# A change to a kernel

A Trainium2 kernel in raw Bass. Each change is traced through the code before it is run; then its result is given, and at the end why.

## The inputs

From the reference program:

~~~python
kernel_name = 'mk_sandwich_d1_jaxref_r8_35c113'
~~~

The reference program's inputs, by name, type and shape:

~~~text
L0_attn_x: float32 [2, 1024, 128]
L0_attn_Wq: float32 [128, 128]
L0_attn_bq: float32 [128]
L0_attn_Wk: float32 [128, 128]
L0_attn_bk: float32 [128]
L0_attn_Wv: float32 [128, 128]
L0_attn_bv: float32 [128]
L0_attn_Wo: float32 [128, 128]
L0_attn_bo: float32 [128]
L0_ffn_Wqkv: float32 [6, 128, 3072]
L0_ffn_q_scale: float32 [6, 64]
L0_ffn_k_scale: float32 [6, 64]
L0_ffn_Wo: float32 [6, 1024, 128]
L0_ffn_ln_g: float32 [6, 128]
L0_ffn_ln_b: float32 [6, 128]
L0_ffn_W1: float32 [6, 128, 682]
L0_ffn_b1: float32 [6, 682]
L0_ffn_W2: float32 [6, 341, 128]
L0_ffn_b2: float32 [6, 128]
~~~

## The kernel

This version passes the check below. Parts that the changes do not touch are left out, as marked.

~~~python
import concourse.bass as bass
from concourse import mybir
from concourse.alu_op_type import AluOpType as ALU
from contextlib import ExitStack
F32 = mybir.dt.float32
BF16 = mybir.dt.bfloat16
I32 = mybir.dt.int32
F32R = mybir.dt.float32r
ACT = mybir.ActivationFunctionType
AX = mybir.AxisListType
P = 128
B, N = 2, 1024
TOK = B * N
TILES = TOK // P
TPB = TILES // B
CH = 512
CHUNKS = TOK // CH
CPB = CHUNKS // B
DEPTH, HEADS, HD, WIN = 6, 16, 64, 32
INNER = HEADS * HD
PAIRS = HEADS // 2
HALF = INNER // 2
FF = 341
FB = 114
FBLK = [(0, 114), (114, 114), (228, 113)]
NW = P // WIN
LA_HD = 8
LA_EPS, LN_EPS, L2_EPS = 1e-6, 1e-5, 1e-12
RSQRT_BITS = 1597463007.0
TQ_BANK, TK_BANK, V_BANK, O_BANK, Y_BANK = (2, 3), (3, 6), (7, 3), (7, 2), 6
def tcol(t):
    return t * P + t // TPB + 1
def ccol(c):
    return c * CH + c // CPB + 1
def program(nc, x, Wq, bq, Wk, bk, Wv, bv, Wo, bo, Wqkv, q_scale, k_scale, Wo6, ln_g, ln_b,
            W1, b1, W2, b2, c_mats, c_rot, c_mask, out):
    ctx = ExitStack()
    with ctx:
        def sb(name, shape, dt=F32):
            return ctx.enter_context(nc.sbuf_tensor(name, shape, dt))
        def sem(name):
            return ctx.enter_context(nc.semaphore(name))
        seeded = []
        def cnt(name):
            seeded.append(sem(name))
            return seeded[-1]
        def cnt2(name):
            return [cnt(f"{name}{i}") for i in range(2)]
# ... lines 49 to 67 left out
        w1 = sb("w1", [P, 2 * FF])
        w2 = sb("w2", [FB, 3, P])
        lng = sb("lng", [P, 1])
        lnb = sb("lnb", [P, 1])
        b1a = sb("b1a", [FB, 3])
        b1g = sb("b1g", [FB, 3])
        b2c = sb("b2c", [P, 1])
        xs = sb("xs", [P, 2, P])
        x_hl = sb("x_hl", [P, 2, 2, P], F32R)
        xsv = sb("xsv", [P, 2, 2, P], F32R)
        sq = sb("sq", [P, 2, 2 * HALF])
        rotA = sb("rotA", [P, 2, 2, 2 * HALF])
        rotB = sb("rotB", [P, 2, 2 * HALF])
        nsq = sb("nsq", [P, 2, HEADS])
        nrm = sb("nrm", [P, 2, HEADS])
        nhalf = sb("nhalf", [P, 2, HEADS])
        rinv = sb("rinv", [P, 2, HEADS])
        rq = sb("rq", [P, 2, 2, 8])
        qT = sb("qT", [P, PAIRS, P])
        kT = sb("kT", [P, PAIRS, WIN + P])
        V = sb("V", [P, 2, INNER])
        prob = sb("prob", [P, 2, HEADS, 2 * WIN])
        mx = sb("mx", [P, HEADS])
        mxn = sb("mxn", [P, HEADS])
        ssum = sb("ssum", [P, HEADS])
        rsum = sb("rsum", [P, HEADS])
        PT = sb("PT", [P, 2, HEADS, P])
        PTp = sb("PTp", [P, 2, HEADS, 2 * WIN])
        oT = sb("oT", [P, PAIRS, P])
        ln_sqb = sb("ln_sqb", [P, CH])
        ln_xcb = sb("ln_xcb", [P, CH])
        ln_ve = sb("ln_ve", [P, 4])
        ln_r = sb("ln_r", [P, 4])
        l4_ve = sb("l4_ve", [P, TILES])
        l4_r = sb("l4_r", [P, TILES])
        xsf = sb("xsf", [P, CH])
        xn = sb("xn", [P, 2, CH])
        gl = sb("gl", [FB, 2, CH])
        hm = rotA[0:FB].rearrange("p t h n -> p t (h n)")[:, :, 0:3 * CH].rearrange("p t (m n) -> p t m n", m=3)
        ps = ctx.enter_context(nc.psum_tensor("ps", [P, 8, CH], F32))
        w_raw = [rotB[:, 0], rotB[:, 1], sq[:, 0]]
        wnat, wT = wo[:, 0:4, :], wo[:, 4:8, :]
        bq_c, bo_c = rsum[:, 0:1], rsum[:, 1:2]
        bkv = sb("bkv", [P, 2, P])
        x_rows = rot_tab[:].rearrange("p a b n -> p (a b n)").rearrange("p (c i f) -> p c i f", c=CHUNKS, i=4)
        centred = V[:].rearrange("p a (b n) -> p (a b) n", b=2)
        normed = rotA[:, 0].rearrange("p a (b n) -> p (a b) n", b=2)
        phiQ = rotA[:, 1].rearrange("p a (b n) -> p (a b) n", b=2)
        ysb = normed
        squares = [ln_sqb[:], xsf[:]]
        relu_q, min_q = xn, sq[:, 1].rearrange("p (b n) -> p b n", b=2)
        relu_k, min_k = (prob[:, i].rearrange("p a n -> p (a n)").rearrange("p (b n) -> p b n", b=2) for i in range(2))
        kz = qT[:].rearrange("p a n -> p (a n)").rearrange("p (b n) -> p b n", b=2)
        phiK = oT[:].rearrange("p a n -> p (a n)").rearrange("p (b n) -> p b n", b=2)
        Vo = rot_tab[:].rearrange("p a b n -> p (a b n)")[:, 0:8 * 130].rearrange("p (b i n) -> p b i n", b=2, i=4)
        rden = xmid[:, 1:1 + 2 * CH].rearrange("p (b n) -> p b n", b=2)
        bd = xmid[:, 2 + 2 * CH:2 + 2 * CH + 4 * P].rearrange("p (b s n) -> p b s n", b=2, s=2)
        att = xn
        s_const, s_bias, s_wla, s_x, s_out = map(sem, ["s_const", "s_bias", "s_wla", "s_x", "s_out"])
        s_wattn, s_wffn = sem("s_wattn"), sem("s_wffn")
        s_init = sem("s_init")
        init_v, init_p = sem("init_v"), sem("init_p")
        wT_done, wT_copied, xT_done, xT_copied = map(sem, ["wT_done", "wT_copied", "xT_done", "xT_copied"])
        l4_cen, l4_sq, l4_var, l4_eps, l4_pow, l4_bc, l4_out = map(
            sem, ["l4_cen", "l4_sq", "l4_var", "l4_eps", "l4_pow", "l4_bc", "l4_out"])
        la_q, la_qmin, la_qexp, la_phiq, la_kv, la_kb, la_v, la_kmin, la_kexp, la_phik = map(
            sem, ["la_q", "la_qmin", "la_qexp", "la_phiq", "la_kv", "la_kb", "la_v", "la_kmin", "la_kexp", "la_phik"])
        la_sum, la_bd, la_den, la_eps, la_rden, la_att, la_y, la_ysb, la_x1 = map(
            sem, ["la_sum", "la_bd", "la_den", "la_eps", "la_rden", "la_att", "la_y", "la_ysb", "la_x1"])
        fin_add, fin_T, fin_copied = map(sem, ["fin_add", "fin_T", "fin_copied"])
        ln_cen, ln_sq, ln_var, ln_eps, ln_pow, ln_bc, ln_mul, ln_out = map(
            cnt, ["ln_cen", "ln_sq", "ln_var", "ln_eps", "ln_pow", "ln_bc", "ln_mul", "ln_out"])
        tab_done = cnt("tab_done")
        xs_done, xhi_done, xlo_done, xsv_done, whi_done, wlo_done = map(
            cnt, ["xs_done", "xhi_done", "xlo_done", "xsv_done", "whi_done", "wlo_done"])
        qk_done, sq_done, prod_done = map(cnt2, ["qk_done", "sq_done", "prod_done"])
# ... lines 144 to 157 left out
        def _(sp):
# ... lines 159 to 174 left out
            with sp.Fori(0, DEPTH) as l:
                sp.wait_ge(v_done[1], l * TILES + 1)
                for i in range(3):
                    sp.dma_start(w_raw[i], Wqkv[bass.ds(l, 1), :, i * INNER:(i + 1) * INNER]
                                 .rearrange("a p n -> (a p) n")).then_inc(s_wattn, 16)
                sp.wait_ge(tab_done, l + 1)
                for qk, s in ((0, q_scale), (1, k_scale)):
                    row = s[bass.ds(l, 1), :].rearrange("a d -> (a d)")
# ... lines 183 to 192 left out
                b1l = b1[bass.ds(l, 1), :].rearrange("a n -> (a n)")
                sp.dma_start(w2[:, 0:2, :], w2l[0:228, :].rearrange("(m k) n -> k m n", m=2)).then_inc(s_wffn, 16)
                sp.dma_start(w2[0:113, 2, :], w2l[228:341, :]).then_inc(s_wffn, 16)
                for dst, o in ((b1a, 0), (b1g, FF)):
                    sp.dma_start(dst[:, 0:2], b1l[o:o + 228].rearrange("(m k) -> k m", m=2),
                                 allow_slow_non_contiguous=True).then_inc(s_wffn, 16)
# ... lines 199 to 206 left out
        N_WATTN, N_WFFN = 10 * 16, 10 * 16
        @block.gpsimd
        def _(pool):
# ... lines 210 to 217 left out
            def ln(n):
                pool.wait_ge(ln_eps, n + 2)
                gp.tensor_tensor(ln_r[:], ln_ve[:], minus_half[:, 0:4], ALU.pow).then_inc(ln_pow, 1)
            def ln4(k):
                pool.wait_ge(l4_eps, k + 1)
                gp.tensor_tensor(l4_r[:], l4_ve[:], minus_half[:], ALU.pow).then_inc(l4_pow, 1)
# ... lines 224 to 231 left out
            def add(l, t, p, h):
                pool.wait_ge(prod_done[h], l * TILES + t + 2)
                gp.tensor_tensor(rotA[:, p, h, :], rotA[:, p, h, :], rotB[:, h, :], ALU.add).then_inc(add_done[h], 1)
            def newton_step(l, t, it):
                done = (l * TILES + t) * 9 + 3 * it + 1
                pool.wait_ge(newton_y, (l * TILES + t) * 3 + it + 1)
                gp.tensor_tensor(newt_z[:], rinv[:], rinv[:], ALU.mult).then_inc(newton, 1)
                pool.wait_ge(newton, done + 1)
                gp.tensor_tensor(newt_u[:], newt_z[:], nhalf[:], ALU.mult).then_inc(newton, 1)
                pool.wait_ge(newton, done + 2)
                gp.tensor_tensor(newt_z[:], newt_u[:], one_half[:], ALU.add).then_inc(newton, 1)
                pool.wait_ge(newton, done + 3)
                gp.tensor_tensor(rinv[:], newt_z[:], rinv[:], ALU.mult).then_inc(newton_y, 1)
            def scale_k(l, t, p):
                pool.wait_ge(newton_y, (l * TILES + t) * 3 + 4)
                kk = rotA[:, p, :, HALF:].rearrange("p h (a d) -> p h a d", d=HD)
                gp.tensor_tensor(kk, kk, rinv[:, :, 8:16].unsqueeze(3).broadcast_to([P, 2, 8, HD]),
                                 ALU.mult).then_inc(kmul_done, 1)
                gp.tensor_scalar(rq[:, p, :, :], rinv[:, :, 0:8], 8.0, None, ALU.mult).then_inc(r_done, 1)
            def normalise(l, t, p):
                pool.wait_ge(rs_done, l * TILES + t + 2)
                gp.tensor_tensor(prob[:, p], prob[:, p], rsum[:].unsqueeze(2).broadcast_to([P, HEADS, 2 * WIN]),
                                 ALU.mult).then_inc(norm_done, 1)
            def weights_low(l, i):
                pool.wait_ge(whi_done, 3 * l + i + 2)
                part = slice(i * INNER, (i + 1) * INNER)
                gp.tensor_tensor(w_lo[:, part], w_raw[i], w_hi[:, part].bitcast(F32), ALU.subtract).then_inc(wlo_done, 1)
            def x_low(l, t, p):
                pool.wait_ge(xhi_done, l * TILES + t + 2)
                gp.tensor_tensor(x_hl[:, p, 1, :], xs[:, p, :], x_hl[:, p, 0, :].bitcast(F32), ALU.subtract).then_inc(xlo_done, 1)
            def slot(l, s, p, qk, av, more=True):
                if qk:
                    add(l, s, p, 0)
                if av:
                    normalise(l, s - 2, p)
                if more:
                    x_low(l, s + 1, 1 - p)
                if qk:
                    add(l, s, p, 1)
                    pool.wait_ge(guess_done, l * TILES + s + 2)
                    newton_step(l, s, 0)
                    newton_step(l, s, 1)
                    newton_step(l, s, 2)
                    scale_k(l, s, p)
            def tables(l):
                pool.wait_ge(s_wattn, l * N_WATTN + N_WATTN)
                pool.wait_ge(prod_done[1], l * TILES + 1)
                for part in range(2):
                    ins = gp.tensor_tensor(rot_tab[:, :, part, :], rot_base[:, :, part, :],
                                           scales[:, part, :].unsqueeze(1).broadcast_to([P, TPB, P]), ALU.mult)
                ins.then_inc(tab_done, 1)
            def layer(l, more):
                slot(l, 1, 1, True, False)
                with pool.Fori(0, TILES // 2 - 2) as j:
                    for p in range(2):
                        slot(l, 2 * j + 2 + p, p, True, True)
                slot(l, TILES - 2, 0, True, True)
                slot(l, TILES - 1, 1, True, True, False)
                slot(l, TILES, 0, False, True, False)
                slot(l, TILES + 1, 1, False, True, False)
                for c in range(CHUNKS):
                    ln(l * CHUNKS + c)
                    if more and c == CHUNKS - 2:
                        weights_low(l + 1, 0)
                        weights_low(l + 1, 1)
                if more:
                    weights_low(l + 1, 2)
                    x_low(l + 1, 0, 0)
                    tables(l + 1)
                    slot(l + 1, 0, 0, True, False)
            ln4(1)
            for i in range(3):
                weights_low(0, i)
            pool.wait_ge(s_const, 48)
            tables(0)
            ln4(2)
            x_low(0, 0, 0)
            slot(0, 0, 0, True, False)
            with pool.Fori(0, DEPTH - 1) as l:
                layer(l, True)
            layer(DEPTH - 1, False)
            ln4(3)
        @block.scalar
        def _(act):
            ac = nc.scalar
            def ln(n):
                act.wait_ge(ln_cen, n + 2)
                act.wait_ge(ln_out, n + 1)
                ac.activation(ln_xcb[:], ps[:, 0, :], ACT.Copy)
                ac.activation(ln_sqb[:], ps[:, 0, :], ACT.Square).then_inc(ln_sq, 1)
            act.wait_ge(s_bias, 64)
            def ln4(k):
                for c in range(CHUNKS):
                    act.wait_ge(l4_cen, 4 * k + c + 1)
                    if k:
                        act.wait_ge(l4_out, 4 * k)
                    if c >= 2:
                        act.wait_ge(l4_var, 4 * k + c - 1)
                    ac.activation(centred[:, c], ps[:, c % 2, :], ACT.Copy)
                    ac.activation(squares[c % 2], ps[:, c % 2, :], ACT.Square).then_inc(l4_sq, 1)
            ln4(0)
            for c in range(CHUNKS):
                act.wait_ge(la_q, c + 1)
                act.wait_ge(la_qmin, c + 1)
# ... lines 336 to 348 left out
            def sq_unit(l, t, h):
                act.wait_ge(qk_done[h], l * TILES + t + 2)
                act.wait_ge(nrm_done[h], l * TILES + t + 1)
                ac.activation(sq[:, h, :], ps[:, 0:2, :].rearrange("p a n -> p (a n)"), ACT.Square).then_inc(sq_done[h], 1)
            def evac_tq(l, t, h):
                act.wait_ge(tq_done[h], l * TILES + t + 2)
                act.wait_ge(s_done, l * TILES + t + 1)
                ac.activation(qT[:, 4 * h:4 * h + 4, :], ps[:, TQ_BANK[h], :].rearrange("p (a n) -> p a n", a=4),
                              ACT.Copy).then_inc(tq_evac[h], 1)
            def evac_tk(l, t, h):
                act.wait_ge(kprev, l * TILES + t + 1)
                act.wait_ge(tk_done[h], l * TILES + t + 2)
                ac.activation(kT[:, 4 * h:4 * h + 4, WIN:], ps[:, TK_BANK[h], :].rearrange("p (a n) -> p a n", a=4),
                              ACT.Copy).then_inc(tk_evac[h], 1)
            def evac_v(l, t, p, h):
                act.wait_ge(v_done[h], l * TILES + t + 2)
                act.wait_ge(av_done[1], l * TILES + t + 1)
                ac.activation(V[:, p, h * HALF:(h + 1) * HALF], ps[:, V_BANK[h], :], ACT.Copy).then_inc(v_evac[h], 1)
            def evac_o(l, t, h):
                act.wait_ge(av_done[h], l * TILES + t + 2)
                act.wait_ge(y_done, l * TILES + t + 1)
                ac.activation(oT[:, 4 * h:4 * h + 4, :], ps[:, O_BANK[h], :].rearrange("p (a n) -> p a n", a=4),
                              ACT.Copy).then_inc(o_evac[h], 1)
            def exps(l, t, p, e):
                if e == 0:
                    act.wait_ge(mxn_done, l * TILES + t + 2)
                for a in range(PAIRS):
                    hh, ae = a // 4, 2 * (a % 4) + e
                    i = e * PAIRS + a
                    ins = ac.activation(prob[:, p, i, :], ps[:, 4 + e, a * 64:a * 64 + 64], ACT.Exp,
                                        bias=mxn[:, i:i + 1], scale=rq[:, p, hh, ae:ae + 1])
                if e:
                    ins.then_inc(exp_done, 1)
            def keep_window(l, t):
                ac.activation(kT[:, :, 0:WIN], kT[:, :, P:P + WIN], ACT.Copy,
                              scale=keep[:, bass.ds(t + 1, 1)]).then_inc(kprev, 1)
            def weights_high(l, i):
                act.wait_ge(s_wattn, l * N_WATTN + N_WATTN)
                part = slice(i * INNER, (i + 1) * INNER)
                ac.activation(w_hi[:, part], w_raw[i], ACT.Copy).then_inc(whi_done, 1)
            def x_high(l, t, p):
                act.wait_ge(xs_done, l * TILES + t + 2)
                if not (isinstance(t, int) and t == 0):
                    act.wait_ge(qk_done[1], l * TILES + t)
                    act.wait_ge(xsv_done, l * TILES + t)
                ac.activation(x_hl[:, p, 0, :], xs[:, p, :], ACT.Copy).then_inc(xhi_done, 1)
            def copy_xs(l, t, p):
                act.wait_ge(xlo_done, l * TILES + t + 2)
                if not (isinstance(t, int) and t < 2):
                    act.wait_ge(v_done[1], l * TILES + t)
                ac.activation(xsv[:, p], x_hl[:, p].bitcast(F32), ACT.Copy).then_inc(xsv_done, 1)
            def slot(l, s, p, score, av, o, qk=True, qk_next=True, norm=None):
                if norm is not None:
                    ln(l * CHUNKS + norm)
                if qk:
                    sq_unit(l, s, 1)
                if score:
                    evac_tk(l, s - 1, 0)
                    evac_tk(l, s - 1, 1)
                    copy_xs(l, s - 1, 1 - p)
                if o:
                    evac_o(l, s - 3, 0)
                if qk_next:
                    x_high(l, s + 1, 1 - p)
                if o:
                    evac_o(l, s - 3, 1)
                if score:
                    exps(l, s - 1, 1 - p, 0)
                if qk_next:
                    sq_unit(l, s + 1, 0)
                if av:
                    evac_v(l, s - 2, p, 0)
                    evac_v(l, s - 2, p, 1)
                if score:
                    exps(l, s - 1, 1 - p, 1)
                    keep_window(l, s - 1)
                if qk:
                    evac_tq(l, s, 0)
                    evac_tq(l, s, 1)
            ln4(1)
            for i in range(3):
                weights_high(0, i)
            ln4(2)
            act.wait_ge(init_p, 3)
            act.wait_ge(init_v, 5)
            def layer(l, more):
                slot(l, 1, 1, True, False, False)
                slot(l, 2, 0, True, True, False)
                with act.Fori(0, TILES // 2 - 2) as j:
                    for i in range(2):
                        slot(l, 2 * j + 3 + i, 1 - i, True, True, True)
                slot(l, TILES - 1, 1, True, True, True, True, False)
                slot(l, TILES, 0, True, True, True, False, False)
                slot(l, TILES + 1, 1, False, True, True, False, False, 0)
                slot(l, TILES + 2, 0, False, False, True, False, False, 1)
                act.wait_ge(s_wffn, l * N_WFFN + N_WFFN)
                for c in range(CHUNKS):
                    if 0 < c < CHUNKS - 1:
                        ln(l * CHUNKS + c + 1)
                    if more and c == CHUNKS - 1:
                        x_high(l + 1, 0, 0)
                    for m, (_, fb) in enumerate(FBLK):
                        k = 3 * c + m
                        act.wait_ge(h_done, l * 12 + k + 2)
                        if k >= 2:
                            act.wait_ge(hm_done, l * 12 + k)
                        ac.activation(gl[0:fb, k % 2, :], ps[0:fb, 5 + k % 2, :], ACT.Gelu,
                                      bias=b1g[0:fb, m:m + 1]).then_inc(gl_done, 1)
                        if more and c == 1:
                            weights_high(l + 1, m)
                        if more and c == CHUNKS - 1 and m == 0:
                            sq_unit(l + 1, 0, 0)
                if more:
                    slot(l + 1, 0, 0, False, False, False)
            x_high(0, 0, 0)
            sq_unit(0, 0, 0)
            slot(0, 0, 0, False, False, False)
            with act.Fori(0, DEPTH - 1) as l:
                layer(l, True)
            layer(DEPTH - 1, False)
            ln4(3)
            for c in range(CHUNKS):
                act.wait_ge(fin_T, c + 1)
                ac.activation(x_rows[:, c], ps[:, c, :].rearrange("p (i f) -> p i f", i=4), ACT.Copy).then_inc(fin_copied, 1)
        @block.vector
        def _(dve):
            ve = nc.vector
            dve.wait_ge(s_const, 48)
            ve.tensor_copy(ident_b[:], ident)
            ve.tensor_copy(mask[:], mask_f[:, 1:2, :].broadcast_to([P, TILES, HD])).then_inc(init_v, 1)
            dve.wait_ge(init_v, 1)
            ve.tensor_copy(mask[:, 0:TILES:TPB, :], mask_f[:, 0:1, :].broadcast_to([P, B, HD])).then_inc(init_v, 1)
            ve.memset(keep[:], 1.0)
            ve.memset(xin[:], 0.0).then_inc(init_v, 1)
            ve.memset(xmid[:], 0.0).then_inc(init_v, 1)
            dve.wait_ge(init_v, 4)
            ve.memset(keep[:, 0:TILES + 1:TPB], 0.0).then_inc(init_v, 1)
            def ln_a(n):
                dve.wait_ge(ln_var, n + 2)
                ve.tensor_scalar(ln_ve[:], ps[:, 1, 0:4], LN_EPS, None, ALU.add).then_inc(ln_eps, 1)
            def ln_b(n, dst):
                dve.wait_ge(ln_bc, n + 2)
                ve.tensor_tensor(dst, ps[:, 1, :], ln_xcb[:], ALU.mult).then_inc(ln_mul, 1)
                dve.wait_ge(ln_mul, n + 2)
                ve.tensor_scalar(dst, dst, lng[:], lnb[:], ALU.mult, ALU.add).then_inc(ln_out, 1)
            def eps4(k):
                dve.wait_ge(l4_var, 4 * k + 4)
                ve.tensor_scalar(l4_ve[:], ps[:, 2, 0:TILES], LN_EPS, None, ALU.add).then_inc(l4_eps, 1)
            def norm4(k, c, dst):
                dve.wait_ge(l4_bc, 4 * k + c + 1)
                ve.tensor_tensor(dst, ps[:, 4 + c, :], centred[:, c], ALU.mult).then_inc(l4_out, 1)
            for c in range(CHUNKS):
                dve.wait_ge(xT_done, c + 1)
                ve.tensor_copy(x1[:, c * CH:(c + 1) * CH], ps[:, 4 + c, :]).then_inc(xT_copied, 1)
            dve.wait_ge(wT_done, 1)
            ve.tensor_copy(wT, ps[:, 3, :].rearrange("p (a n) -> p a n", a=4)).then_inc(wT_copied, 1)
# ... lines 505 to 529 left out
            def block_diagonal(b):
                dve.wait_ge(la_sum, CPB * (b + 1))
                ve.tensor_tensor(bd[:, b, 0], ps[:, 6 + b, 0:P], blocks, ALU.mult)
                ve.tensor_scalar(bd[:, b, 1], blocks, ps[:, 6 + b, P:P + 1], None, ALU.mult).then_inc(la_bd, 1)
# ... lines 534 to 549 left out
            for c in range(CHUNKS):
# ... lines 551 to 553 left out
                dve.wait_ge(l4_out, 4 + c + 1)
                xc = x1[:, c * CH:(c + 1) * CH]
                ve.tensor_tensor(xc, xc, xn[:, c % 2], ALU.add).then_inc(la_x1, 1)
            eps4(2)
            for c in range(CHUNKS):
                norm4(2, c, xin[:, ccol(c):ccol(c) + CH])
            dve.wait_ge(l4_out, 12)
            def shift(dst, src, col, width):
                ve.tensor_copy(dst[0:64, :], src[0:64, bass.ds(col, width)])
                return ve.tensor_copy(dst[64:P, :], src[64:P, bass.ds(col - 1, width)])
            def products(l, t, p, h):
                dve.wait_ge(sq_done[h], l * TILES + t + 2)
                if not (isinstance(t, int) and t == 0):
                    dve.wait_ge(tk_done[h], l * TILES + t)
                dve.wait_ge(add_done[h], l * TILES + t + 1)
                tab = rot_tab[:, bass.ds(t % TPB, 1), :, :].rearrange("p a s n -> p (a s) n")
                qk = ps[:, 0:2, :].rearrange("p a (h d) -> p a h d", d=HD)
                ve.tensor_tensor(rotA[:, p, h, :].rearrange("p (a h d) -> p a h d", a=2, d=HD), qk,
                                 tab[:, 0, :].rearrange("p (a d) -> p a d", a=2).unsqueeze(2).broadcast_to([P, 2, 8, HD]),
                                 ALU.mult)
                swapped = ps[:, 0:2, :].rearrange("p a (h x f) -> p (a h) x f", x=2, f=32)[:, :, ::-1, :]
                ve.tensor_tensor(rotB[:, h, :].rearrange("p (a h d) -> p a h d", a=2, d=HD), swapped,
                                 tab[:, 1, :].rearrange("p (a d) -> p a d", a=2).unsqueeze(2).broadcast_to([P, 2, 8, HD]),
                                 ALU.mult).then_inc(prod_done[h], 1)
            def square_sums(h):
                ve.tensor_reduce(nrm[:, h, :], sq[:, h, :].rearrange("p (a d) -> p a d", d=HD), AX.X,
                                 ALU.add).then_inc(nrm_done[h], 1)
            def guess(l, t):
                dve.wait_ge(nrm_done[1], l * TILES + t + 2)
                dve.wait_ge(r_done, l * TILES + t + 1)
                ve.tensor_scalar(nsq[:], nrm[:], L2_EPS * L2_EPS, None, ALU.max).then_inc(nsq_done, 1)
                dve.wait_ge(nsq_done, l * TILES + t + 2)
                ve.tensor_scalar(nhalf[:], nsq[:], -0.5, None, ALU.mult)
                ve.tensor_scalar(rinv[:].bitcast(I32), nsq[:].bitcast(I32), -0.5, RSQRT_BITS,
                                 ALU.mult, ALU.add).then_inc(guess_done, 1)
            def sums(l, t, p):
                dve.wait_ge(exp_done, l * TILES + t + 2)
                ve.tensor_reduce(ssum[:], prob[:, p], AX.X, ALU.add).then_inc(sum_done, 1)
                dve.wait_ge(sum_done, l * TILES + t + 2)
                ve.reciprocal(rsum[:], ssum[:]).then_inc(rs_done, 1)
            def build_xs(l, t, p):
                if not (isinstance(t, int) and t == 0):
                    dve.wait_ge(xlo_done, l * TILES + t)
                shift(xs[:, p, :], xin, tcol(t), P).then_inc(xs_done, 1)
            def spread(l, t, p, windows=range(NW)):
                if 0 in windows:
                    dve.wait_ge(norm_done, l * TILES + t + 2)
                    if not (isinstance(t, int) and t == 0):
                        dve.wait_ge(av_done[1], l * TILES + t)
                for w in windows:
# ... lines 604 to 611 left out
            def maxima(l, t, p):
                dve.wait_ge(s_done, l * TILES + t + 2)
                ve.tensor_reduce(mx[:], ps[:, 4:6, :].rearrange("p e (a n) -> p (e a) n", n=2 * WIN), AX.X,
                                 ALU.max).then_inc(mx_done, 1)
                dve.wait_ge(mx_done, l * TILES + t + 2)
                dve.wait_ge(r_done, l * TILES + t + 2)
                ve.scalar_tensor_tensor(mxn[:].rearrange("p (e h a) -> p e h a", e=2, h=2),
                                        mx[:].rearrange("p (e h a) -> p e h a", e=2, h=2), -1.0,
                                        rq[:, p, :, :].rearrange("p h (a e) -> p e h a", e=2),
                                        ALU.mult, ALU.mult).then_inc(mxn_done, 1)
            def residual(l, t):
                dve.wait_ge(y_done, l * TILES + t + 2)
                col = tcol(t)
                ve.tensor_tensor(xmid[:, bass.ds(col, P)], ps[:, Y_BANK, 0:P], xin[:, bass.ds(col, P)],
                                 ALU.add).then_inc(xmid_done, 1)
            def ffn_out(l, c):
                dve.wait_ge(f_done, l * CHUNKS + c + 2)
                col = ccol(c)
                ve.scalar_tensor_tensor(xin[:, col:col + CH], ps[:, 7, :], b2c[:], xmid[:, col:col + CH],
                                        ALU.add, ALU.add).then_inc(xout_done, 1)
            def shift_chunk(l, c):
                if c:
                    dve.wait_ge(ln_cen, l * CHUNKS + c + 1)
                shift(xsf, xmid, ccol(c), CH).then_inc(xsf_done, 1)
            def slot(l, s, p, qk, score, av, y, more):
                if qk:
                    products(l, s, p, 0)
                if y:
                    residual(l, s - 4)
                if qk:
                    square_sums(0)
                if more:
                    build_xs(l, s + 1, 1 - p)
                if av:
                    sums(l, s - 2, p)
                if qk:
                    products(l, s, p, 1)
                    square_sums(1)
                    guess(l, s)
                if av:
                    spread(l, s - 2, p, range(0, 1))
                if score:
                    maxima(l, s - 1, 1 - p)
                if av:
                    spread(l, s - 2, p, range(1, NW))
            def layer(l, more):
                slot(l, 1, 1, True, True, False, False, True)
                slot(l, 2, 0, True, True, True, False, True)
                slot(l, 3, 1, True, True, True, False, True)
                with dve.Fori(0, TILES // 2 - 3) as j:
                    for p in range(2):
                        slot(l, 2 * j + 4 + p, p, True, True, True, True, True)
                slot(l, TILES - 2, 0, True, True, True, True, True)
                slot(l, TILES - 1, 1, True, True, True, True, False)
                n = l * CHUNKS
                dve.wait_ge(s_wffn, l * N_WFFN + N_WFFN)
                dve.wait_ge(xmid_done, l * TILES + CH // P + 1)
                shift_chunk(l, 0)
                slot(l, TILES, 0, False, True, True, True, False)
                residual(l, TILES - 3)
                sums(l, TILES - 1, 1)
                ln_a(n)
                shift_chunk(l, 1)
                spread(l, TILES - 1, 1)
                ln_b(n, xn[:, 0, :])
                residual(l, TILES - 2)
                ln_a(n + 1)
                for c in range(CHUNKS):
                    head = more and c == CHUNKS - 1
                    if head:
                        dve.wait_ge(xout_done, l * CHUNKS + 2)
                        build_xs(l + 1, 0, 0)
                    for m, (_, fb) in enumerate(FBLK):
                        k = 3 * c + m
                        dve.wait_ge(gl_done, l * 12 + k + 2)
                        if m == 0 and c >= 2:
                            dve.wait_ge(f_done, l * CHUNKS + c)
                        ve.scalar_tensor_tensor(hm[0:fb, c % 2, m, :], ps[0:fb, 3 + k % 2, :], b1a[0:fb, m:m + 1],
                                                gl[0:fb, k % 2, :], ALU.add, ALU.mult).then_inc(hm_done, 1)
                        if c == 0 and m == 0:
                            residual(l, TILES - 1)
                        if m == 0 and c + 2 < CHUNKS:
                            shift_chunk(l, c + 2)
                        if m == 0 and 0 < c < CHUNKS - 1:
                            ln_a(n + c + 1)
                        if m == int(not more) and c:
                            ffn_out(l, c - 1)
                        if m == 0 and head:
                            dve.wait_ge(tab_done, l + 3)
                            products(l + 1, 0, 0, 0)
                        if m == 1 and c + 1 < CHUNKS:
                            ln_b(n + c + 1, xn[:, (c + 1) % 2, :])
                if more:
                    square_sums(0)
                    build_xs(l + 1, 1, 1)
                    products(l + 1, 0, 0, 1)
                    square_sums(1)
                ffn_out(l, CHUNKS - 1)
                if more:
                    guess(l + 1, 0)
            build_xs(0, 0, 0)
            dve.wait_ge(tab_done, 2)
            slot(0, 0, 0, True, False, False, False, True)
            with dve.Fori(0, DEPTH - 1) as l:
                layer(l, True)
            layer(DEPTH - 1, False)
            eps4(3)
            for c in range(CHUNKS):
                norm4(3, c, normed[:, c])
            for c in range(CHUNKS):
                dve.wait_ge(l4_out, 12 + c + 1)
                ve.tensor_tensor(normed[:, c], normed[:, c], x1[:, c * CH:(c + 1) * CH], ALU.add).then_inc(fin_add, 1)
        @block.tensor
        def _(pe):
            te = nc.tensor
            def mm(o, lhsT, rhs, start=True, stop=True, **kw):
                return te.matmul(o, lhsT, rhs, start=start, stop=stop, **kw)
            def tr(o, i):
                return te.matmul(o, i, ident, start=True, stop=True, is_transpose=True)
            def ln_a(l, c):
                pe.wait_ge(xsf_done, l * CHUNKS + c + 2)
                if c:
                    pe.wait_ge(ln_sq, l * CHUNKS + c + 1)
                mm(ps[:, 0, :], centre, xsf[:]).then_inc(ln_cen, 1)
            def ln_b(n):
                pe.wait_ge(ln_sq, n + 2)
                pe.wait_ge(ln_out, n + 1)
                for i in range(4):
                    ins = mm(ps[:, 1, i:i + 1], ln_sqb[:, i * P:(i + 1) * P], ones_m[:, 0:1])
                ins.then_inc(ln_var, 1)
            def ln_c(n):
                pe.wait_ge(ln_pow, n + 2)
                pe.wait_ge(ln_out, n + 1)
                for i in range(4):
                    ins = tr(ps[:, 1, i * P:(i + 1) * P], ln_r[:, i:i + 1].broadcast_to([P, P]))
                ins.then_inc(ln_bc, 1)
            def var4(k, c):
                pe.wait_ge(l4_sq, 4 * k + c + 1)
                for i in range(4):
                    j = 4 * c + i
                    ins = mm(ps[:, 2, j:j + 1], squares[c % 2][:, i * P:(i + 1) * P], ones_m[:, 0:1])
                ins.then_inc(l4_var, 1)
            def ln4(k, src, ready=None):
                for c in range(CHUNKS):
                    if ready:
                        pe.wait_ge(ready, c + 1)
                    if c >= 2:
                        var4(k, c - 2)
                    mm(ps[:, c % 2, :], centre, src(c)).then_inc(l4_cen, 1)
                var4(k, 2)
                var4(k, 3)
# ... lines 763 to 768 left out
            def x1_chunk(c):
                return x1[:, c * CH:(c + 1) * CH]
            pe.wait_ge(s_const, 48)
            pe.wait_ge(s_x, 64)
# ... lines 773 to 782 left out
            def sums(c):
                pe.wait_ge(la_phik, c + 1)
                for i in range(4):
                    ins = mm(ps[:, 6 + c // CPB, 0:P + 1], phiK[:, c % 2, i * P:(i + 1) * P], Vo[:, c % 2, i, 0:P + 1],
                             start=(c % CPB == 0 and i == 0), stop=(c % CPB == CPB - 1 and i == 3))
                ins.then_inc(la_sum, 1)
            for c in range(CHUNKS):
                pe.wait_ge(l4_out, 4 if c else 2)
                if c >= 2:
                    pe.wait_ge(la_qexp, c - 1)
                    pe.wait_ge(la_v, c - 1)
                mm(ps[:, c % 2, :], wT[:, 0, :], normed[:, c]).then_inc(la_q, 1)
                for i in range(4):
                    ins = mm(ps[:, 2 + 2 * (c % 2) + i // 2, (i % 2) * 256:(i % 2) * 256 + 256],
                             normed[:, c, i * P:(i + 1) * P], wT[:, 1:3, :].rearrange("p a n -> p (a n)"))
                ins.then_inc(la_kv, 1)
# ... lines 799 to 801 left out
            def project_la(c):
                pe.wait_ge(la_att, c + 1)
                if c >= 2:
                    pe.wait_ge(la_ysb, c - 1)
                mm(ps[:, 4 + c % 2, :], wT[:, 3, :], att[:, c % 2]).then_inc(la_y, 1)
            pe.wait_ge(la_qexp, CHUNKS)
            pe.wait_ge(la_v, CHUNKS)
            for c in range(CHUNKS):
                pe.wait_ge(la_bd, c // CPB + 1)
                pe.wait_ge(la_phiq, c + 1)
                if c >= 2:
                    project_la(c - 2)
                mm(ps[:, c % 2, :], bd[:, c // CPB, 0], phiQ[:, c])
                mm(ps[:, 2 + c % 2, :], bd[:, c // CPB, 1], phiQ[:, c]).then_inc(la_den, 1)
            project_la(2)
            project_la(3)
            ln4(1, lambda c: ysb[:, c], la_ysb)
            ln4(2, x1_chunk, la_x1)
            def split_mm(o, parts, col):
                mm(o, parts[:, 0, :], w_hi[:, col:col + HALF], stop=False)
                mm(o, parts[:, 0, :], w_lo[:, col:col + HALF], start=False, stop=False)
                return mm(o, parts[:, 1, :], w_hi[:, col:col + HALF], start=False)
            def qk(l, t, p, h):
                if h == 0:
                    pe.wait_ge(wlo_done, 3 * l + 4)
                    pe.wait_ge(xlo_done, l * TILES + t + 2)
                pe.wait_ge(prod_done[1 - h], l * TILES + t + h + 1)
                pe.wait_ge(sq_done[1 - h], l * TILES + t + h + 1)
                for a in range(2):
                    o = a * INNER + h * HALF
                    ins = split_mm(ps[:, a, :], x_hl[:, p], o)
                ins.then_inc(qk_done[h], 1)
            def tq(l, t, p, h):
                if h and not (isinstance(t, int) and t < 2):
                    pe.wait_ge(v_evac[1], l * TILES + t)
                pe.wait_ge(add_done[h], l * TILES + t + 2)
                for i in range(4):
                    ins = tr(ps[:, TQ_BANK[h], i * P:(i + 1) * P], rotA[:, p, h, i * P:(i + 1) * P])
                ins.then_inc(tq_done[h], 1)
            def tk(l, t, p, h):
                if h == 0:
                    pe.wait_ge(tq_evac[1], l * TILES + t + 2)
                elif not (isinstance(t, int) and t < 2):
                    pe.wait_ge(xmid_done, l * TILES + t - 1)
                pe.wait_ge(kmul_done, l * TILES + t + 2)
                for i in range(4):
                    ins = tr(ps[:, TK_BANK[h], i * P:(i + 1) * P], rotA[:, p, h, HALF + i * P:HALF + (i + 1) * P])
                ins.then_inc(tk_done[h], 1)
            def v(l, t, p, h):
                if h == 0:
                    pe.wait_ge(xsv_done, l * TILES + t + 2)
                    pe.wait_ge(o_evac[0], l * TILES + t + 1)
                o = 2 * INNER + h * HALF
                split_mm(ps[:, V_BANK[h], :], xsv[:, p], o).then_inc(v_done[h], 1)
            def scores(l, t):
                pe.wait_ge(exp_done, l * TILES + t + 1)
                for e in range(2):
                    if e:
                        pe.wait_ge(tk_evac[1], l * TILES + t + 2)
                    mm(ps[:, 4 + e, :], ident_b[:], mask[:, bass.ds(t, 1), :].broadcast_to([P, PAIRS, 2 * WIN]),
                       stop=False, skip_group_check=True)
                for a in range(PAIRS):
                    for w in range(NW):
                        for e in range(2):
                            ins = mm(ps[WIN * w:WIN * w + WIN, 4 + e, a * 64:a * 64 + 64],
                                     qT[64 * e:64 * e + 64, a, WIN * w:WIN * w + WIN],
                                     kT[64 * e:64 * e + 64, a, WIN * w:WIN * w + 2 * WIN],
                                     start=False, stop=True, skip_group_check=True)
                ins.then_inc(s_done, 1)
            def av(l, t, p, h):
# ... lines 872 to 874 left out
                for i in range(4):
                    for e in range(2):
                        a = 4 * h + i
                        o = (2 * a + e) * HD
                        mm(ps[64 * e:64 * e + 64, O_BANK[h], i * P:(i + 1) * P], V[:, p, o:o + HD],
                           PT[:, p, e * PAIRS + a, :], start=(i == 0), skip_group_check=True)
                for i in range(4):
                    for e in range(2):
                        a = 4 * h + i
                        o = (2 * a + e) * HD
                        ins = mm(ps[64 * e:64 * e + 64, O_BANK[h], i * P:i * P + 2 * WIN], V[P - WIN:P, 1 - p, o:o + HD],
                                 PTp[P - WIN:P, p, e * PAIRS + a, :], start=False, skip_group_check=True)
                ins.then_inc(av_done[h], 1)
            def project(l, t):
                pe.wait_ge(o_evac[0], l * TILES + t + 2)
                pe.wait_ge(o_evac[1], l * TILES + t + 2)
                pe.wait_ge(xmid_done, l * TILES + t + 1)
                for a in range(PAIRS):
                    ins = mm(ps[:, Y_BANK, 0:P], wo[:, a, :], oT[:, a, :], start=(a == 0), stop=(a == PAIRS - 1))
                ins.then_inc(y_done, 1)
            def slot(l, s, p, score, av_v, o, has_qk=True, qk_next=True):
                if o:
                    av(l, s - 3, 1 - p, 0)
                if has_qk:
                    qk(l, s, p, 1)
                if score:
                    tk(l, s - 1, 1 - p, 0)
                    tk(l, s - 1, 1 - p, 1)
                if o:
                    av(l, s - 3, 1 - p, 1)
                if score:
                    scores(l, s - 1)
                if av_v:
                    v(l, s - 2, p, 0)
                    v(l, s - 2, p, 1)
                if qk_next:
                    qk(l, s + 1, 1 - p, 0)
                if o:
                    project(l, s - 3)
                if has_qk:
                    tq(l, s, p, 0)
                    tq(l, s, p, 1)
            def ffn_out(l, c):
                pe.wait_ge(hm_done, l * 12 + 3 * c + 4)
                if c:
                    pe.wait_ge(xout_done, l * CHUNKS + c + 1)
                for m, (o, fb) in enumerate(FBLK):
                    ins = mm(ps[:, 7, :], w2[0:fb, m, :], hm[0:fb, c % 2, m, :], start=(m == 0), stop=(m == 2))
                ins.then_inc(f_done, 1)
            pe.wait_ge(init_v, 4)
            pe.wait_ge(init_p, 3)
            def layer(l, more):
                slot(l, 1, 1, True, False, False)
                slot(l, 2, 0, True, True, False)
                with pe.Fori(0, TILES // 2 - 2) as j:
                    for i in range(2):
                        slot(l, 2 * j + 3 + i, 1 - i, True, True, True)
                slot(l, TILES - 1, 1, True, True, True, True, False)
                slot(l, TILES, 0, True, True, True, False, False)
                n = l * CHUNKS
                ln_a(l, 0)
                av(l, TILES - 2, 0, 0)
                av(l, TILES - 2, 0, 1)
                ln_b(n)
                v(l, TILES - 1, 1, 0)
                v(l, TILES - 1, 1, 1)
                project(l, TILES - 2)
                ln_c(n)
                ln_a(l, 1)
                av(l, TILES - 1, 1, 0)
                av(l, TILES - 1, 1, 1)
                ln_b(n + 1)
                pe.wait_ge(s_wffn, l * N_WFFN + N_WFFN)
                for c in range(CHUNKS):
                    for m, (o, fb) in enumerate(FBLK):
                        k = 3 * c + m
                        if m == 0:
                            pe.wait_ge(ln_out, n + c + 2)
                        if k == 1:
                            pe.wait_ge(xmid_done, l * TILES + TILES + 1)
                        if k >= 2:
                            pe.wait_ge(hm_done, l * 12 + k)
                        mm(ps[0:fb, 3 + k % 2, :], w1[:, o:o + fb], xn[:, c % 2, :])
                        mm(ps[0:fb, 5 + k % 2, :], w1[:, FF + o:FF + o + fb], xn[:, c % 2, :]).then_inc(h_done, 1)
                        if k == 0:
                            project(l, TILES - 1)
                            ln_c(n + 1)
                        if m == 0 and c:
                            ffn_out(l, c - 1)
                            if c + 1 < CHUNKS:
                                ln_b(n + c + 1)
                        if more and c == CHUNKS - 1 and m == 0:
                            pe.wait_ge(s_wattn, l * N_WATTN + 2 * N_WATTN)
                            qk(l + 1, 0, 0, 0)
                        if more and c == CHUNKS - 1 and m == 2:
                            qk(l + 1, 0, 0, 1)
                        if m == 1 and 0 < c < CHUNKS - 1:
                            ln_c(n + c + 1)
                        if m == 2 and c + 2 < CHUNKS:
                            ln_a(l, c + 2)
                ffn_out(l, CHUNKS - 1)
                if more:
                    qk(l + 1, 1, 1, 0)
                    tq(l + 1, 0, 0, 0)
                    tq(l + 1, 0, 0, 1)
            pe.wait_ge(s_wattn, N_WATTN)
            qk(0, 0, 0, 0)
            slot(0, 0, 0, False, False, False)
            with pe.Fori(0, DEPTH - 1) as l:
                layer(l, True)
            layer(DEPTH - 1, False)
            pe.wait_ge(xout_done, DEPTH * CHUNKS + 1)
            ln4(3, lambda c: xin[:, ccol(c):ccol(c) + CH])
            for c in range(CHUNKS):
                pe.wait_ge(fin_add, c + 1)
                for i in range(4):
                    ins = tr(ps[:, c, i * P:(i + 1) * P], normed[:, c, i * P:(i + 1) * P])
                ins.then_inc(fin_T, 1)
_INS = ['L0_attn_x', 'L0_attn_Wq', 'L0_attn_bq', 'L0_attn_Wk', 'L0_attn_bk', 'L0_attn_Wv', 'L0_attn_bv',
        'L0_attn_Wo', 'L0_attn_bo', 'L0_ffn_Wqkv', 'L0_ffn_q_scale', 'L0_ffn_k_scale', 'L0_ffn_Wo',
        'L0_ffn_ln_g', 'L0_ffn_ln_b', 'L0_ffn_W1', 'L0_ffn_b1', 'L0_ffn_W2', 'L0_ffn_b2']
def _constants():
    import numpy as np
    i = np.arange(P)
    mats = np.stack([np.eye(P), np.eye(P) - 1.0 / P, (i[:, None] // LA_HD == i[None, :] // LA_HD),
                     np.full((P, P), 1.0 / P)], 1).astype(np.float32)
    half = np.arange(0, HD, 2, dtype=np.float32)
    inv_freq = (np.float32(1.0) / np.float32(10000.0) ** (half / np.float32(HD))).astype(np.float32)
    pos = np.arange(N, dtype=np.float32)
    freqs = pos[:, None] * inv_freq[None, :]
    base = (half + np.float32(0.4 * HD)) / np.float32(1.4 * HD)
    power = (pos - N // 2) / np.float32(WIN // 2)
    scale = (base[None, :] ** power[:, None]).astype(np.float32)
    cos, sin = np.cos(freqs), np.sin(freqs)
    both = []
# ... lines 1010 to 1018 left out
def kernel(**inputs):
# ... lines 1020 to 1026 left out
    for name, a in given.items():
        arrays[f"in_{name}"] = a
        args.append(nc.dram_tensor(f"in_{name}", a.shape, mybir.dt.from_np(a.dtype), kind="ExternalInput").ap())
    o = nc.dram_tensor("out_0", (B, N, P), F32, kind="ExternalOutput").ap()
# ... lines 1031 to 1034 left out
~~~

## The check

Each version is built for the chip and then run in the instruction-level simulator with its race detector on. The run must end, and the outputs must be finite and agree with the reference within bounds. A version can fail by a data race, a semaphore race, a deadlock, NaN or inf, wrong values, a read of memory that it has not written, or a refusal by the build. The simulator fills memory that was never written with NaN and refuses most reads of bytes that still belong to an earlier tile.

## Change 1, to the kernel above

~~~diff
--- before.py
+++ after.py
@@ -103,7 +103,8 @@
         xsf = sb("xsf", [P, CH])
         xn = sb("xn", [P, 2, CH])
         gl = sb("gl", [FB, 2, CH])
-        hm = rotA[0:FB].rearrange("p t h n -> p t (h n)")[:, :, 0:3 * CH].rearrange("p t (m n) -> p t m n", m=3)
+        hm = [sb("hm", [FB, 3, CH]),
+              rotA[0:FB, 1].rearrange("p h n -> p (h n)")[:, 0:3 * CH].rearrange("p (m n) -> p m n", m=3)]
         ps = ctx.enter_context(nc.psum_tensor("ps", [P, 8, CH], F32))
         w_raw = [rotB[:, 0], rotB[:, 1], sq[:, 0]]
         wnat, wT = wo[:, 0:4, :], wo[:, 4:8, :]
@@ -291,11 +292,10 @@
                 slot(l, TILES + 1, 1, False, True, False)
                 for c in range(CHUNKS):
                     ln(l * CHUNKS + c)
-                    if more and c == CHUNKS - 2:
-                        weights_low(l + 1, 0)
-                        weights_low(l + 1, 1)
+                    if more and c == 1:
+                        for i in range(3):
+                            weights_low(l + 1, i)
                 if more:
-                    weights_low(l + 1, 2)
                     x_low(l + 1, 0, 0)
                     tables(l + 1)
                     slot(l + 1, 0, 0, True, False)
@@ -445,7 +445,7 @@
                 for c in range(CHUNKS):
                     if 0 < c < CHUNKS - 1:
                         ln(l * CHUNKS + c + 1)
-                    if more and c == CHUNKS - 1:
+                    if more and c == CHUNKS - 2:
                         x_high(l + 1, 0, 0)
                     for m, (_, fb) in enumerate(FBLK):
                         k = 3 * c + m
@@ -454,9 +454,9 @@
                             act.wait_ge(hm_done, l * 12 + k)
                         ac.activation(gl[0:fb, k % 2, :], ps[0:fb, 5 + k % 2, :], ACT.Gelu,
                                       bias=b1g[0:fb, m:m + 1]).then_inc(gl_done, 1)
-                        if more and c == 1:
+                        if more and c == 0:
                             weights_high(l + 1, m)
-                        if more and c == CHUNKS - 1 and m == 0:
+                        if more and c == CHUNKS - 2 and m == 2:
                             sq_unit(l + 1, 0, 0)
                 if more:
                     slot(l + 1, 0, 0, False, False, False)
@@ -677,16 +677,20 @@
                 residual(l, TILES - 2)
                 ln_a(n + 1)
                 for c in range(CHUNKS):
-                    head = more and c == CHUNKS - 1
-                    if head:
+                    if more and c == CHUNKS - 2:
                         dve.wait_ge(xout_done, l * CHUNKS + 2)
                         build_xs(l + 1, 0, 0)
+                    if more and c == CHUNKS - 1:
+                        dve.wait_ge(tab_done, l + 3)
+                        products(l + 1, 0, 0, 0)
+                        square_sums(0)
+                        build_xs(l + 1, 1, 1)
                     for m, (_, fb) in enumerate(FBLK):
                         k = 3 * c + m
                         dve.wait_ge(gl_done, l * 12 + k + 2)
                         if m == 0 and c >= 2:
                             dve.wait_ge(f_done, l * CHUNKS + c)
-                        ve.scalar_tensor_tensor(hm[0:fb, c % 2, m, :], ps[0:fb, 3 + k % 2, :], b1a[0:fb, m:m + 1],
+                        ve.scalar_tensor_tensor(hm[c % 2][0:fb, m, :], ps[0:fb, 3 + k % 2, :], b1a[0:fb, m:m + 1],
                                                 gl[0:fb, k % 2, :], ALU.add, ALU.mult).then_inc(hm_done, 1)
                         if c == 0 and m == 0:
                             residual(l, TILES - 1)
@@ -696,14 +700,9 @@
                             ln_a(n + c + 1)
                         if m == int(not more) and c:
                             ffn_out(l, c - 1)
-                        if m == 0 and head:
-                            dve.wait_ge(tab_done, l + 3)
-                            products(l + 1, 0, 0, 0)
                         if m == 1 and c + 1 < CHUNKS:
                             ln_b(n + c + 1, xn[:, (c + 1) % 2, :])
                 if more:
-                    square_sums(0)
-                    build_xs(l + 1, 1, 1)
                     products(l + 1, 0, 0, 1)
                     square_sums(1)
                 ffn_out(l, CHUNKS - 1)
@@ -919,7 +918,7 @@
                 if c:
                     pe.wait_ge(xout_done, l * CHUNKS + c + 1)
                 for m, (o, fb) in enumerate(FBLK):
-                    ins = mm(ps[:, 7, :], w2[0:fb, m, :], hm[0:fb, c % 2, m, :], start=(m == 0), stop=(m == 2))
+                    ins = mm(ps[:, 7, :], w2[0:fb, m, :], hm[c % 2][0:fb, m, :], start=(m == 0), stop=(m == 2))
                 ins.then_inc(f_done, 1)
             pe.wait_ge(init_v, 4)
             pe.wait_ge(init_p, 3)
@@ -963,10 +962,11 @@
                             ffn_out(l, c - 1)
                             if c + 1 < CHUNKS:
                                 ln_b(n + c + 1)
-                        if more and c == CHUNKS - 1 and m == 0:
+                        if more and c == CHUNKS - 2 and m == 2:
+                            pe.wait_ge(ln_out, n + CHUNKS + 1)
                             pe.wait_ge(s_wattn, l * N_WATTN + 2 * N_WATTN)
                             qk(l + 1, 0, 0, 0)
-                        if more and c == CHUNKS - 1 and m == 2:
+                        if more and c == CHUNKS - 1 and m == 1:
                             qk(l + 1, 0, 0, 1)
                         if m == 1 and 0 < c < CHUNKS - 1:
                             ln_c(n + c + 1)
~~~

### Trace

1. Hunks in order.
 - `hm`: one view over both halves of `rotA` becomes a list: a new SBUF tensor `[FB, 3, CH]`, and a view of `rotA[0:FB, 1]`.
 - GpSimd `layer`: three `weights_low` at c == 1, formerly two at c == 2 and one after the loop.
 - ScalarE: `x_high(l+1,0,0)` moves from c == 3 to c == 2, `weights_high` from c == 1 to c == 0, `sq_unit(l+1,0,0)` from (3, m 0) to (2, m 2).
 - VectorE: `build_xs(l+1,0,0)` moves to the head of c == 2; `products(l+1,0,0,0)`, `square_sums(0)` and `build_xs(l+1,1,1)` to the head of c == 3; `hm` indexing.
 - TensorE: `hm` indexing; `qk(l+1,0,0,0)` at (2, m 2) behind a new `ln_out` wait; `qk(l+1,0,0,1)` at (3, m 1). These write PSUM banks 0 and 1.

2. The new `hm[0]` takes 3·512·4 = 6144 bytes per partition. Lines 49 to 67 hold other allocations, so no total can be formed; the printed buffers come to roughly 116 KiB against about 208 KiB usable. `rotA[0:FB, 1]` flattens to 2048 floats, and `0:3 * CH` takes 1536 of them. Both entries accept `[0:fb, m, :]`, start at partition 0 and are fp32, so VectorE may write them and TensorE read them. Rows 0:fb of each block are written before `ffn_out` reads exactly those rows.

3. Can ScalarE hang at c == 0? After Gelu k=0 it meets `act.wait_ge(s_wattn, l * N_WATTN + N_WATTN)` for layer l+1. SP issues the raw weight loads after `v_done[1]` reaches (l+1)·16+1, the last V of layer l, which TensorE issues before its FFN loop. The scale loads need `tab_done` at l+2, met by layer l's own tables. Lines 183 to 192 are left out; if the `wo` load waits for the last projection, TensorE issues `project(l, TILES - 1)` right after the k=0 matmuls, and its `o_evac` and `xmid_done` needs come from before the loop. No printed dependency passes through Gelu k=1.

4. Does `weights_high` overwrite `w_hi` in use? `s_wattn` is complete only after the loads that followed the last `v_done[1]`; the earlier `qk` matmuls precede it on TensorE, whose matmuls complete in program order as the Trainium skill's tensor engine page states. `w_hi` and `w_lo` therefore have no reader left.

5. GpSimd at c == 1 finishes `ln(n+1)`, then needs `whi_done` up to 3(l+1)+4, given after Gelu k=2. Gelu k=2 needs h k=2 and `hm_done` of k=0. TensorE before k=2 passes `ln_c(n+1)`, whose power GpSimd supplied before stopping, and the k=1 wait on `xmid_done`, from VectorE's `residual(l, TILES - 1)` at k=0. Nothing there asks for `ln(n+2)`, so GpSimd resumes.

6. Next, c == 2. VectorE first waits `xout_done` at 4l+2: seed 1 plus `ffn_out(l, 0)`, done by VectorE at (1, m 0). Tile 0 reads `xin` columns 0 to 128, inside the first pad and chunk 0. ScalarE runs `ln(n+3)` before `x_high`; it needs `ln_a(l, 3)`, issued by TensorE at (1, m 2), and `ln_out` of n+2 from VectorE at (1, m 1). `x_high` then gets `xs_done`. Old readers of `x_hl[:, 0]` (tile 14's `qk`, `x_low`, `copy_xs`) are covered by the `qk_done` and `v_done` chains of layer l.

7. TensorE at (2, m 2): does `pe.wait_ge(ln_out, n + CHUNKS + 1)` ever pass? With seed 1, n+5 means n+4 outputs, the last being LN n+3. Its chain: TensorE `ln_b(n+3)` at (2, m 0), VectorE `ln_a(n+3)` at k=6, GpSimd `ln(n+3)`, TensorE `ln_c(n+3)` at (2, m 1), VectorE `ln_b(n+3)` after k=7. All TensorE parts precede the wait, and VectorE's k=7 needs only Gelu k=7. It passes.

8. Banks 0 and 1 at that `qk`: bank 1's last reader is the LN n+3 multiply, followed by `ln_out`. Bank 0's Copy and Square by ScalarE precede `ln_sq`, which is upstream of that same `ln_out`. TensorE issues no later `ln_a`, `ln_b` or `ln_c` (`c + 2 < CHUNKS` and `c + 1 < CHUNKS` are false where it matters). No bank conflict with the LN.

9. `qk` also needs `wlo_done` 3(l+1)+4, seed plus all three low parts, and `xlo_done` (l+1)·16+2, from GpSimd `x_low(l+1,0,0)` after `ln(n+3)`. ScalarE's `x_high` already ran. `sq_unit` then overwrites `sq[:, 0]`, which is `w_raw[2]`: could `weights_low(l+1, 2)` still be reading? `qk_done[0]` lies behind the third `wlo_done`, so that read has ended. The same closes `rotB[:, 0]` and `rotB[:, 1]`.

10. VectorE at the head of c == 3: `tab_done` l+3 = seed, tables 0 to l+1. GpSimd `tables(l+1)` needs only `s_wattn` and `prod_done[1]` (l+1)·16+1, the old layer's total. `sq_done[0]` comes from ScalarE after Gelu k=8, not after k=9. VectorE's k=8 work is already issued, so no cycle.

11. `products` writes `rotA[:, 0, 0, :]`, and GpSimd's `add` updates it at once. Chunk 2's activations, being read by `ffn_out(l, 2)`, now sit in the separate `hm[0]`, so nothing overlaps. Chunk 3 uses `rotA[:, 1]`; the next writer there, `products(l+1,1,1,0)`, follows VectorE's `ffn_out(l, 3)`, which waits for `f_done`. Tile 15's transposes of `rotA[:, 1]` ended before `maxima` saw `s_done`. Chunk 2's write of `hm[0]` waits `f_done` 4l+2, chunk 0's matmul.

12. `build_xs(l+1,1,1)` waits `xlo_done` (l+1)·16+1, already met, and overwrites `xs[:, 1]` after tile 15's readers. Columns up to 256 lie in chunk 0. `square_sums(0)` reads `sq` behind the `sq_done[0]` wait in `products`.

13. TensorE at (3, m 1): k=9 and k=10 need `hm_done` for k≤7 and k≤8, and `ffn_out(l, 2)` needs k≤8; all precede VectorE's new block. `qk(l+1,0,0,1)` needs `prod_done[0]` and `sq_done[0]` at (l+1)·16+2, both given by that block, which waits on steps 9 and 10. ScalarE's second square follows Gelu k=11, and VectorE's second products follow its k=11; TensorE issues h k=11 after this `qk`, which does not need them. The last layer has `more` False and takes no moved block.

14. Nothing found fails. The riskiest new access is the early `qk` into banks 0 and 1, closed by `pe.wait_ge(ln_out, n + CHUNKS + 1)`. What remains open is the unprinted allocation total and the unseen SP lines. The forecast is that the version passes.

Verdict before the run: it passes the check (chance of passing: 88 in 100).

### Result

The version passed the check.

## Why change 1 passed

A near version failed with a data race:

~~~text
PsumBankConflict: PSUM bank conflict (core 0): DVE READ(ps) and the earlier PE WRITE(ps) both use PSUM bank 1, partitions 0-31, and nothing orders them: the earlier instruction is PE instruction #2482 and engine DVE is only synchronized with PE instructions through #2474.
Prior Instruction I-4938 :  PE Matmult out=[dt.float32@ps_set+512:[[4096, 128], [1, 512]]] in=[dt.float32r@w_hi_set+1024:[[3072, 128], [1, 512]], dt.float32r@x_hl_set+128:[[512, 128], [1, 128]]] start_tensor_calc=False stop_tensor_calc=True tile_size=(128, 128) tile_position=(0, 0)  update:S[qk_done0]++1
[cut]
~~~

From that version to this one:

~~~diff
--- before.py
+++ after.py
@@ -964,4 +964,5 @@
                                 ln_b(n + c + 1)
                         if more and c == CHUNKS - 2 and m == 2:
+                            pe.wait_ge(ln_out, n + CHUNKS + 1)
                             pe.wait_ge(s_wattn, l * N_WATTN + 2 * N_WATTN)
                             qk(l + 1, 0, 0, 0)
~~~

The riskiest move is `qk(l + 1, 0, 0, 0)` to chunk 2, block 2: it writes PSUM banks 0 and 1, and without a further wait the FFN layer norm may still be reading bank 1 (bank 0 is free by then, since `ln_b(n + 3)` at block 0 waited for `ln_sq`). At block 1 TensorE issues `ln_c(n + 3)`, whose transposes fill bank 1. VectorE then reads that bank in `ve.tensor_tensor(dst, ps[:, 1, :], ln_xcb[:], ALU.mult)`.

The added `pe.wait_ge(ln_out, n + CHUNKS + 1)` needs seed plus n+4 outputs, so that read has ended before `qk` starts. It cannot deadlock, because every TensorE instruction that feeds it was issued earlier.

The near version differs only by this line. Its message names the matmul on `ps_set+512` (bank 1) updating `qk_done0`, the sixth of this `qk`, and a VectorE read. The reader is likely this multiply: PE #2474 and #2482 are eight apart, which fits the two k=8 matmuls plus six `qk` matmuls after the last transpose, if only matmuls are counted.

In the old order `pe.wait_ge(ln_out, n + c + 2)` at c = 3 stood before `qk` and gave the same value. The rule, from the message and the Trainium skill's PSUM page: two engines may not touch one bank in the same partitions unordered.

On a chip. No chip run of this version is shown, and a pass in the simulator leaves that open.

The trace in hindsight. The forecast was right. Steps 7 and 8 decided it: the new wait can be met, and it covers the last readers of banks 0 and 1.

Step 13 is false in one place: `prod_done[0]` and `sq_done[0]` are "both given by that block". Only `prod_done[0]` is; `sq_done[0]` is raised by ScalarE's `sq_unit(l+1, 0, 0)` after Gelu k=8. The conclusion stands, since `products` itself waits for that count.

Step 3 touched left-out lines 183 to 192, and step 2 left the SBUF total open. The pass settles both for this build and the simulator: it fits, and no hang arose.

To carry over. When a matmul is hoisted earlier into a PSUM bank that another phase still uses, check that a wait on that bank's last reader stands before its new place, and that everything feeding the wait is issued before it.
